# Normalised, gated two-direction scan block over image rows and columns

A Trainium2 kernel in Tile, and a series of changes to it. Each change is traced through the code, then its result is given.

For four images of 128 channels and 96 × 96 pixels, the kernel normalises by groups, projects, applies SiLU and short convolutions, runs a decaying scan, gates the result and adds it to the output. Work runs in phases of six steps of four pairs: `pair` handles the first `LAG` = 6 pairs, `pair_on` the rest with gating six pairs behind, and `tail` drains. TensorE writes the eight PSUM banks of one `psum` tile, ScalarE does SiLU and tanh, VectorE and GpSimd do the scans and sums, and the sync queue carries the loads and stores. A phase's last three steps reuse the SiLU planes and gates of its first three, held in "sil" slots or stored in the DRAM tiles `kept_sil` and `kept`. Tile inserts the semaphores from the tile accesses, while `tc.manual_schedule` names all five engines.

## The inputs

The reference program's inputs, by name, type and shape:

~~~text
x: float32 [4, 128, 96, 96]
L0_conv_in_proj_w: float32 [512, 32]
L0_conv_in_proj_b: float32 [512]
L0_conv_dw_w: float32 [256, 1, 5]
L0_conv_ssm_in_w: float32 [32, 256]
L0_conv_ssm_delta_w: float32 [32, 256]
L0_conv_ssm_delta_b: float32 [32]
L0_conv_ssm_b_w: float32 [32, 256]
L0_conv_ssm_b_b: float32 [32]
L0_conv_ssm_c_w: float32 [32, 256]
L0_conv_ssm_c_b: float32 [32]
L0_conv_ssm_d: float32 [32]
L0_conv_ssm_out_w: float32 [256, 32]
L0_conv_mix_w: float32 [256, 64]
L0_conv_mix_b: float32 [256]
L0_conv_out_proj_w: float32 [128, 256]
L0_conv_out_proj_b: float32 [128]
L0_conv_fuse_w: float32 [128, 512]
L0_conv_fuse_b: float32 [128]
~~~

## The kernel

This version passes the check below. Parts that the changes do not touch are left out, as marked.

~~~python
from contextlib import ExitStack
import concourse.bass as bass
import concourse.tile as tile
from concourse import mybir
from concourse._compat import with_exitstack
from concourse.masks import make_identity
F32 = mybir.dt.float32
I32 = mybir.dt.int32
AF = mybir.ActivationFunctionType
ALU = mybir.AluOpType
P = 128
B, DIM, HH, WW = 4, 128, 96, 96
L = HH * WW
HID, MH, K = 256, 32, 5
GN_GROUPS, GN_EPS = 32, 1e-5
DMIN, DMAX = 0.999, 0.9999
MID, HALF = 0.99945, 0.00044998
PAD = K // 2
R = 4
LN = 16
NS = HH // LN
N = LN * WW // R
M = WW // R
LAG = 6
UB = 8
NP = NS * R
TURN = (1, 2, 3, 0)
# ... lines 28 to 37 left out
):
    nc = tc.nc
    wp = ctx.enter_context(tc.tile_pool(name="weights", bufs=1))
    big = ctx.enter_context(tc.tile_pool(name="big", bufs=1))
    sp = ctx.enter_context(tc.tile_pool(name="stats", bufs=2))
    ps = ctx.enter_context(tc.tile_pool(name="psum", bufs=1, space=bass.MemoryType.PSUM))
    dp = ctx.enter_context(tc.tile_pool(name="kept", bufs=1, space=bass.MemoryType.DRAM))
    acc = big.tile([P, R, HH, M], F32, name="acc")
    accf = acc.rearrange("p r h m -> p (r h m)")
    x_in = [big.tile([P, R, N + 1], F32, name=f"x_in{s}") for s in range(2)]
# ... lines 48 to 71 left out
    NU = len(units)
    psum = ps.tile([P, 8, 512], F32, name="psum")
    SSM, TAPS, PROJ = 0, 0, (4, 5)
    FRONT = (7, 6, 2, 3)
    def bank(i):
        return psum[:, i, :]
    def mm(o, col, lhsT, rhs, start, stop):
        r = slice(32 * col, 32 * col + 32)
        nc.tensor.matmul(o[r, : rhs.shape[-1]], lhsT, rhs, start=start, stop=stop,
                         skip_group_check=True)
    gmeans = wp.tile([P, 2, P], F32, name="gmean")
# ... lines 83 to 97 left out
    gmask = wp.tile([P, 4], F32, name="gmask")
# ... lines 99 to 109 left out
    SC = 384
    NSC = L // SC
    stats, free = {}, [FRONT[1]]
    def stats_of(b):
        if b not in stats:
            stats[b] = sp.tile([P, NSC, 6], F32, tag="bn", name=f"bn_{b}")
        return stats[b]
    def product(o, lhsT, rhs):
        for c in range(4):
            mm(o, c, lhsT[:, 32 * c : 32 * c + 32], rhs, True, True)
    def stats_first(b):
        mv = sp.tile([P, 2], F32, tag="mv", name=f"mv_{b}")
# ... lines 122 to 125 left out
        mean = sp.tile([P, 1], F32, tag="mean", name=f"mean_{b}")
        nc.vector.tensor_copy(mean, pm[:, 0:1])
        dev = sp.tile([P, 1], F32, tag="dev", name=f"dev_{b}")
        nc.vector.tensor_sub(dev, mv[:, 0:1], mean)
        ex = sp.tile([P, 1], F32, tag="ex", name=f"ex_{b}")
        nc.vector.scalar_tensor_tensor(ex, dev, dev, mv[:, 1:2], ALU.mult, ALU.add)
        gm4 = sp.tile([P, 4], F32, tag="gm4", name=f"gm4_{b}")
# ... lines 133 to 137 left out
        var = sp.tile([P, 2], F32, tag="var", name=f"var_{b}")
        nc.vector.tensor_scalar_add(var, pv[:, 0:2], GN_EPS)
        inv = sp.tile([P, 2], F32, tag="inv", name=f"inv_{b}")
        std = sp.tile([P, 2], F32, tag="err", name="std")
# ... lines 142 to 145 left out
        wns = sp.tile([P, 2, P], F32, tag="wn", name=f"wn_{b}")
# ... lines 147 to 149 left out
        bn = sp.tile([P, 8], F32, tag="bnorm", name=f"bnorm_{b}")
# ... lines 151 to 159 left out
    def stats_finish(b):
        mv, mean, dev, ex, gm4, var, inv, err, wns, bn = (
            sp.tile([P] + shape, F32, tag=tag, name=f"{tag}_{b}")
# ... lines 163 to 168 left out
        def newton():
            nc.gpsimd.tensor_mul(err, inv, inv)
            nc.gpsimd.tensor_mul(err, err, var)
            nc.gpsimd.tensor_scalar(err, err, -0.5, 1.5, ALU.mult, ALU.add)
            nc.gpsimd.tensor_mul(inv, inv, err)
        def gather():
            nc.vector.bn_aggr(mv, stats[b].rearrange("p c s -> p (c s)"))
        def means():
            product(pm[:, 0:1], gmean, mv[:, 0:1])
        def spreads():
            nc.vector.tensor_copy(mean, pm[:, 0:1])
            nc.gpsimd.tensor_sub(dev, mv[:, 0:1], mean)
            nc.gpsimd.tensor_mul(ex, dev, dev)
            nc.gpsimd.tensor_add(ex, ex, mv[:, 1:2])
            nc.gpsimd.tensor_scalar(gm4, gmask, mean, None, ALU.mult)
        def variances():
            for e in range(2):
                product(pm[:, e : e + 1], gmeans[:, e, :], ex)
        def guess():
            bits = inv.bitcast(I32)
            nc.vector.tensor_single_scalar(bits, var.bitcast(I32), 1, ALU.logical_shift_right)
            nc.vector.tensor_scalar(bits, bits, -1.0, float(0x5F3759DF), ALU.mult, ALU.add)
            newton()
        def scale_w():
            for e in range(2):
                nc.gpsimd.tensor_scalar(wns[:, e, :], w_in[:, e, :], inv[:, e : e + 1], None, ALU.mult)
        def biases():
            product(pm[:, 0:4], wn, gm4)
            for g in range(4):
                for q in range(R):
                    mm(pm[:, 4 + g : 5 + g], q, wn[0:32, 32 * g : 32 * g + 32], mean[0:32, :], True, True)
        def finish():
            nc.vector.tensor_sub(bn, b_in, pm[:, 0:8])
            nc.gpsimd.tensor_scalar(bn[:, 2:4], bn[:, 2:4], 0.5, None, ALU.mult)
            stats[b] = (wns, bn)
# ... lines 204 to 216 left out
    def half(s):
        return slice(64 * s, 64 * s + 64)
    def fresh(step):
        return step * UB < NU and step % NS < NS // 2
    def load_front(step, s, r, q):
        if fresh(step):
            un = units[step * UB + s]
            nc.sync.dma_start(
                x_in[s][r, q, :], xs[un["b"], un["lay"], r, q, bass.ds(un["st"] * N, N + 1)]
            )
    def gate_at(un):
        return (un["p"] + PAD) % R, (un["p"] + PAD) // R
    def mirror(n):
        if n % NP < NP // 2:
            return None
        st, k = divmod(n % NP, R)
        return (NS - 1 - st) * R + TURN.index(R - 1 - TURN[k])
    def load_gate(i):
        if i < NU and mirror(i // 2) is None:
            un = units[i]
            q, _ = gate_at(un)
            nc.sync.dma_start(
                x_in[un["s"]][half(1 - un["s"]), q, :],
                xs[un["b"], un["lay"], half(1 - un["s"]), q, bass.ds(un["st"] * N, N + 1)],
            )
    def load(src, name, queue=nc.sync):
        t = wp.tile(list(src.shape), F32, tag=name, name=name)
        queue.dma_start(t, src)
        return t
    def load_x(chunks):
        for c, n in chunks:
            nc.sync.dma_start(accf[:, bass.ds(c * SC, n * SC)], xr[b0, :, bass.ds(c * SC, n * SC)])
            for e in range(c, c + n):
                nc.vector.bn_stats(stats_of(b0)[:, e, :], accf[:, bass.ts(e, SC)])
    rp = ctx.enter_context(tc.tile_pool(name="shared", bufs=1))
    def shared():
        return rp.tile([P, 16 * P], F32, tag="shared", name="shared")
    b0 = phases[0][0]
    mid = wp.tile([P, 1], F32, name="mid")
    nc.gpsimd.memset(mid, MID)
    first_table = wp.tile([P, 1], F32, name="first_table")
# ... lines 258 to 261 left out
    w_out_fuse = shared()
    nc.sync.dma_start(w_out_fuse[:, 0 : 2 * HID + 4 * P], fuse)
    w_main = load(main, "main")
    for s in range(2):
# ... lines 266 to 280 left out
    def less_of(p):
        return 1 if p < 2 else 0
    def less_rows(s, p):
        low = 64 * ((less_of(p) + s + 1) % 2)
        return slice(low, low + 64)
    band = wp.tile([P, 2, R, 4, 32], F32, name="band")
    less = wp.tile([P, R, 4, 32], F32, name="less")
    w_fin = wp.tile([P, 4, 2, P], F32, name="w_fin")
    b_fin = wp.tile([P, 1], F32, name="b_fin")
    id32 = wp.tile([P, 32], F32, name="id32")
# ... lines 291 to 312 left out
    wk = ctx.enter_context(tc.tile_pool(name="work", bufs=2))
    gates = [wk.tile([P, 2, 2, N], F32, tag=f"gate{e}", bufs=1, name=f"gate{e}") for e in range(2)]
    kept = [
        [dp.tile([P, 2, 2, N], F32, tag=f"kept{e}_{m}", name=f"kept{e}_{m}") for m in range(NP // 2)]
# ... lines 317 to 320 left out
    for ph in range(0, 2 * B - 2, 2):
        singles = [ph * NP + t for t in range(NP) if t % R > 1]
        places = singles * 2
        if ph == 0:
            places = singles[2:] * 2 + [LAG - 1, NP - 4, NP - 3, NP - 2]
        for c, t in enumerate(sorted(places)):
            chunk_plan.setdefault(t, []).append((ph // 2 + 1, c))
    def chunks_of(t):
        return chunk_plan.get(t, [])
    def load_chunks(t):
        ahead = chunks_of(t - 1) + chunks_of(t) + chunks_of(t + 1)
        for b, c in ahead:
            if (b, c) not in loaded and len(chunks) < 3:
                loaded.add((b, c))
                chunks[b, c] = wk.tile([P, SC], F32, tag="xs", bufs=3, name=f"xs_{b}_{c}")
                nc.sync.dma_start(chunks[b, c], xr[b, :, bass.ts(c, SC)])
    loaded = set()
    def stats_chunks(t):
        for b, c in chunks_of(t):
            if (b, c) not in chunks:
                load_chunks(t)
            nc.vector.bn_stats(stats_of(b)[:, c, :], chunks.pop((b, c)))
    sils = {}
    kept_sil = [
        [dp.tile([P, 2, 2, N + 1], F32, tag=f"sil{e}_{g}", name=f"sil{e}_{g}") for g in range(R)]
        for e in range(2)
    ]
    def front(i, banks):
        for _ in front_parts(i, banks):
            pass
    def front_parts(i, banks, half=False):
        step, g = divmod(i, R)
        if step * UB >= NU:
            return
        st = step % NS
        if st in (NS // 2, NS // 2 + 1):
            sils[step] = sils[step - 1 - 2 * (st - NS // 2)]
        elif st == NS - 1 and g < 3:
            load_silu(step, (g + 1,))
        elif g == 0 and fresh(step):
            sils[step] = wk.tile([P, 2, 2, 4, N + 1], F32, tag="sil", name=f"sil_{step}")
        if fresh(step):
            yield from compute_front(step, g, banks, half)
        if st == 0:
            for j in range(2):
                edges(step, g, j, nc.gpsimd)
        after_front(step, g)
    def edges(step, g, j, engine):
        sil = sils[step]
        if j == 0:
            for s in range(2):
                engine.memset(sil[64 * s : 64 * s + 64, s, 0, g, 0:1], 0.0)
        elif g < 2:
            engine.memset(sil[:, :, 1, g, 0:1], 0.0)
    def after_front(step, g):
        if step % NS == NS - 2:
            for s in range(2):
                load_front(step + 2, s, half(s), slice(g, g + 1))
        elif step % NS < NS - 2:
            if g == R - 1:
                for s in range(2):
                    load_front(step + 1, s, slice(64 * s, 64 * s + 32), slice(0, R))
            for s in range(2):
                load_front(step + 1, s, slice(64 * s + 32, 64 * s + 64), slice(g, g + 1))
        if g == R - 1 and fresh(step):
            keep_lone(step)
        if step and step % NS == 0:
            keep_silu(step, g)
    def keep_silu(step, g):
        nc.sync.dma_start(kept_sil[step // NS % 2][g], sils[step][:, :, :, g, :])
    def load_silu(step, gs):
        if 0 in gs:
            sils[step] = wk.tile([P, 2, 2, 4, N + 1], F32, tag="sil", name=f"sil_{step}")
        for g in gs:
            nc.sync.dma_start(sils[step][:, :, :, g, :], kept_sil[step // NS % 2][g])
    def in_proj(step, g, s, j, bk):
        for c in range(4):
            in_proj_tile(step, g, s, j, bk, c)
    def in_proj_tile(step, g, s, j, bk, c):
        wn = stats[units[step * UB]["b"]][0]
        r = slice(64 * s + 32 * j, 64 * s + 32 * j + 32)
        m, q = (c, g) if j else (g, R - 1 - c if s else c)
        mm(bank(bk), c, wn[r, s, 32 * m : 32 * m + 32], x_in[s][r, q, :], True, True)
    def silu(step, g, s, j, bk):
        bn = stats[units[step * UB]["b"]][1]
        nc.scalar.activation(
            sils[step][:, s, j, g, :],
            bank(bk)[:, : N + 1],
            AF.Silu,
            bias=bn[:, 1:2] if j else bn[:, 4 + g : 5 + g],
        )
    def silu_both(step, g, j, b0):
        bn = stats[units[step * UB]["b"]][1]
        nc.scalar.activation(
            sils[step][:, :, j, g, :],
            psum[:, b0 : b0 + 2, : N + 1],
            AF.Silu,
            bias=bn[:, 1:2] if j else bn[:, 4 + g : 5 + g],
        )
    def compute_front(step, g, banks, half=False):
        parts = [(s, j) for s in range(2) for j in range(2)]
        for s, j in parts:
            in_proj(step, g, s, j, banks[2 * s + j])
        yield
        for s, j in parts:
            silu(step, g, s, j, banks[2 * s + j])
            if half and (s, j) == (0, 1):
                yield
    def gate(bi, s, j, to):
        un = units[bi]
        q, off = gate_at(un)
        r = slice(64 * (1 - s) + 32 * j, 64 * (1 - s) + 32 * j + 32)
        nc.tensor.matmul(bank(to)[:, :N], stats[un["b"]][0][r, s, :], x_in[s][r, q, off : off + N],
                         start=True, stop=True)
    def gate_tile(n, s, j, to, c):
        un = units[2 * n + s]
        q, off = gate_at(un)
        r = slice(64 * (1 - s) + 32 * j, 64 * (1 - s) + 32 * j + 32)
        mm(bank(to), c, stats[un["b"]][0][r, s, bass.ts(c, 32)], x_in[s][r, q, off : off + N],
           True, True)
    turning = (6, 0, 2)
    def ssm(bi, s):
        k = bi - NU + 8 + s
        return turning[k % 3] if bi >= NU - 8 else SSM + 2 * s
    def out_of(bi, s, j):
        z = tbs[bi]
        r = slice(64 * j + 32 * s, 64 * j + 32 * s + 32)
        nc.tensor.matmul(bank(ssm(bi, s) + j)[:, :N], w_so[r, bass.ts(j, P)], z[r, :],
                         start=(bi, s) not in seeded, stop=True, skip_group_check=True)
    def out_tile(bi, s, j, c):
        r = slice(64 * j + 32 * s, 64 * j + 32 * s + 32)
        mm(bank(ssm(bi, s) + j), c, w_so[r, bass.ds(j * P + 32 * c, 32)], tbs[bi][r, :], False, True)
    seeded = set()
    def under(bi, s):
        seeded.add((bi, s))
        nc.scalar.copy(psum[:, ssm(bi, s) : ssm(bi, s) + 2, :N], us[bi][:, s])
    def tanh_one(n, to, s, j, bk):
        bn = stats[units[2 * n]["b"]][1]
        nc.scalar.activation(
            to[:, s, j, :], bank(bk)[:, :N], AF.Tanh, bias=bn[:, 2 + j : 3 + j], scale=0.5
        )
    def tanh_into(n, to, j, source):
        bn = stats[units[2 * n]["b"]][1]
        nc.scalar.activation(to, source, AF.Tanh, bias=bn[:, 2 + j : 3 + j], scale=0.5)
    def keep(n):
        return kept[n // NP % 2][n % NP]
    old_gates = {}
    def tile_of(n):
        return gates[n % 2]
    def load_kept(n):
        m = mirror(n)
        if n % NP < 3 and 1 < n < NU // 2:
            nc.sync.dma_start(tile_of(n), kept[n // NP % 2][n % NP])
        if n < NU // 2 - R and m is not None:
            nc.sync.dma_start(tile_of(n), kept[n // NP % 2][m])
    def load_last(t):
        n = NU // 2 - R
        if t == n:
            lasts.append(wk.tile([P, 2, 2, 4, N + 1], F32, tag="sil", name="last_gates"))
        for e in ((0, 1), (), (2,), (3,))[t - n]:
            old_gates[n + e] = lasts[0][:, :, :, e, :N]
            nc.sync.dma_start(old_gates[n + e], kept[n // NP % 2][mirror(n + e)])
    lasts = []
    def gating(bi, s):
        v = units[bi + s]["v"] = us[bi][:, s]
        m = mirror(bi // 2)
        if m is None:
            g = tile_of(bi // 2)[:, s]
        else:
            g = old_gates.get(bi // 2, tile_of(bi // 2))[:, 1 - s, :, ::-1]
        pz = psum[:, ssm(bi, s) : ssm(bi, s) + 2, :N]
        if (bi, s) not in seeded:
            nc.vector.tensor_add(pz, pz, v)
        nc.vector.scalar_tensor_tensor(v, g, 1.0, pz, ALU.add, ALU.mult)
    us = {}
    def columns(step, sil, k):
        if fresh(step):
            return sil[..., k : k + N]
        return sil[..., 1 - k : 1 - k + N][..., ::-1]
    def blocks(step):
        return [sils[step][:, s if fresh(step) else 1 - s, 0] for s in range(2)]
    def conv(i, banks, alone=False):
        step, p = units[i]["step"], units[i]["p"]
        sil, k, b0 = blocks(step), less_of(p), min(banks)
        for s in range(2):
            for g in range(4):
                mm(bank(b0 + s), g, band[:, s, p, g, :], columns(step, sil[s][:, g, :], 1 - k),
                   True, alone)
    def alone(p):
        return p in (0, R - 1)
    edge_sil = [
        [dp.tile([4, 4, 32, N + 1], F32, tag=f"edge{e}_{st}", name=f"edge{e}_{st}") for st in range(NS // 2)]
# ... lines 513 to 515 left out
    def edge_of(step):
        st = step % NS
        return edge_sil[step // NS % 2][st if fresh(step) else NS - 1 - st]
    def keep_lone(step):
        for e, r in enumerate((slice(96, P), slice(0, 32))):
            for s in range(2):
                nc.sync.dma_start(
                    edge_of(step)[2 * e + s].rearrange("g c n -> c g n"), sils[step][r, s, 0, :, :]
                )
    def load_lone(step):
        lone[step] = wk.tile([P, 4, N + 1], F32, tag="lone", bufs=1, name=f"lone_{step}")
        nc.sync.dma_start(lone[step], edge_of(step).rearrange("a g c n -> (g c) a n"))
    def add_lone(i, banks):
        step, p = units[i]["step"], units[i]["p"]
# ... lines 530 to 534 left out
        nc.vector.scalar_tensor_tensor(
# ... lines 536 to 539 left out
            ALU.mult,
            ALU.add,
        )
    def conv_less(i, banks, copy=True):
        step, p = units[i]["step"], units[i]["p"]
        sil, k, b0 = blocks(step), less_of(p), min(banks)
        for g in range(4):
            for s in range(2):
                r = less_rows(s, p)
                mm(bank(b0 + s), g, less[r, p, g, :], columns(step, sil[s][r, g, :], k),
                   False, True)
        if copy:
            copy_u(i, banks)
    def copy_u(i, banks):
        b0 = min(banks)
        if banks == PROJ:
            for s in range(2):
                nc.scalar.copy(us[i][:, s, 0, :], bank(b0 + s)[:, :N])
        else:
            nc.scalar.copy(us[i][:, :, 0, :], psum[:, b0 : b0 + 2, :N])
    def less_both(i, banks):
        step, p = units[i]["step"], units[i]["p"]
        sil, k = blocks(step), less_of(p)
        for g in range(4):
            for s in range(2):
                r = less_rows(s, p)
                mm(bank(banks[s]), g, less[r, p, g, :], columns(step, sil[s][r, g, :], k), False, True)
    def new_u(i):
        us[i] = wk.tile([P, 2, 2, N], F32, tag="u", bufs=LAG + 2, name=f"u_{units[i]['id']}")
    def taps(i, ks, first=None):
        un = units[i]
        step = un["step"]
        sil = sils[step][:, :, 1] if fresh(step) else sils[step][:, ::-1, 1, ::-1]
        part = psum[:, TAPS : TAPS + 2, :N]
        for k in ks:
            off, q = divmod(un["p"] + k, R)
            src = columns(step, sil[:, :, q, :], off)
            if k == 0 and first:
                first.tensor_scalar_mul(part, src, w_tap[:, 0:1])
            elif k == 0:
                nc.scalar.activation(part, src, AF.Copy, scale=w_tap[:, 0:1])
            else:
                nc.vector.scalar_tensor_tensor(
# ... lines 583 to 586 left out
                    ALU.mult,
                    ALU.add,
                )
    scans, tbs, tms = {}, {}, {}
    qb, qc, qa, qs = (slice(MH * i, MH * (i + 1)) for i in range(4))
    def proj(i, banks, apart=False, between=None):
        step, p = units[i]["step"], units[i]["p"]
        if step not in scans:
            t0 = wk.tile([P, N, R], F32, tag="t0", name=f"t0_{step}")
            scans[step] = t0.rearrange("p n r -> p r n")
        ta = scans[step]
        tb = tbs[i] = wk.tile([P, N], F32, tag="t1", bufs=LAG + 1, name=f"t1_{units[i]['id']}")
# ... lines 599 to 612 left out
        tm = tms[i] = wk.tile([P, N], F32, tag="tm", bufs=1, name=f"tm_{units[i]['id']}")
# ... lines 614 to 626 left out
    def decay(i):
        a = scans[units[i]["step"]][64:P, units[i]["p"], :]
        return (a, tms[i][64:P, :], HALF, MID, ALU.mult, ALU.add)
    def scale_s(i):
        s = tbs[i][0:64, :]
        nc.scalar.activation(s, s, AF.Copy, scale=d_sb[0:64, 0:1])
    def first_tap(i):
        if i < NU:
            taps(i, range(1))
    def scan(step, part):
# ... lines 637 to 645 left out
        nc.vector.tensor_tensor_scan(
            seq[64:P, r], seq[64:P, r], seq[0:64, r], init, ALU.mult, ALU.add
        )
    def outputs(i, copy=nc.gpsimd.tensor_copy, engine=nc.gpsimd, r=slice(0, N)):
        ta, tb, p = scans[units[i]["step"]], tbs[i], units[i]["p"]
        engine.tensor_mul(ta[0:64, p, r], tb[64:P, r], ta[64:P, p, r])
        engine.tensor_add(tb[0:64, r], ta[0:64, p, r], tb[0:64, r])
        if copy:
            copy(tb[64:P, :], tb[0:64, :])
    done, reload = [], []
    def planes(t, at):
        r, lines = at
        return t.rearrange("p (r h m) -> p r h m", r=R, m=M)[:, r, lines, :]
    def send():
        for b, at in done:
            nc.sync.dma_start(planes(out[b], at), planes(accf, at))
            if b + 1 < B:
                reload.append((b + 1, at))
        done.clear()
    def with_bias(bu):
        return bu["order"] == "H" and bu["st"] >= NS // 2
    def accumulate(bu, bk, adder=nc.gpsimd, last=False):
        b, s, p, st = bu["b"], bu["s"], bu["p"], bu["st"]
        py = bank(bk)
        direct, biased = last and (s == 1 or bu["order"] == "H"), with_bias(bu)
        for j in range(2):
            for c in range(4):
# ... lines 673 to 675 left out
        if not direct:
            ys = wk.tile([P, N], F32, tag="ys", bufs=4, name=f"ys_{bu['id']}")
# ... lines 678 to 689 left out
        else:
            part = acc[:, p, bass.ts(st, LN), :]
            y = y.rearrange("p (h m) -> p h m", m=M)
        def add():
            if direct and biased:
                adder.scalar_tensor_tensor(part, y, b_fin, part, ALU.add, ALU.add)
            else:
                adder.tensor_add(part, y, part)
            k = TURN.index(bu["p"])
            if bu["order"] == "H" and bu["st"] >= NS // 2:
                lines = bass.ts(st, LN)
                if b + 1 == B and bu["st"] == NS - 1 and k > 1:
                    done.append((b, (slice(p, p + 1), lines)))
                elif k == 1:
                    done.append((b, (slice(1, 3), lines)))
                elif k == 3:
                    done.append((b, (slice(0, R, 3), lines)))
        return add
    later = {}
    def piece(t, place):
        later.pop((t % NP, place), lambda: None)()
    waiting, held = [], []
    def recurrence(t):
        i, k = 2 * t, t % R
        if k < 2 and 0 <= t // R - 1 < NU // UB:
            scan(t // R - 1, k)
        if 0 <= i - 10 < NU:
            outputs(i - 10)
    def head_banks(t):
        return PROJ if t % 2 or t >= LAG else FRONT[1::-1]
    early = [None]
    def pair(t):
        i = 2 * t
# ... lines 723 to 731 left out
                add_lone(i, banks)
            else:
                conv_less(i, banks, False)
                for s in range(2):
                    nc.vector.tensor_copy(us[i][:, s, 0, :], bank(min(banks) + s)[:, :N])
            first_tap(i + 2)
            front(t + R, FRONT if banks == PROJ else (5, 4, 2, 3))
        recurrence(t)
        stats_chunks(t)
        load_chunks(t + 2)
        proj(i, banks)
        n, s = divmod(t, 2)
        if s == 0:
            early[0] = tile_of(n) if n < 2 else shared()[:, : 4 * N].rearrange(
                "p (s j n) -> p s j n", s=2, j=2
            )
        for j in range(2):
            gate(2 * n, s, j, 2 + j)
        for j in range(2):
            tanh_one(n, early[0], s, j, 2 + j)
        load_gate(2 * n + s + UB)
        for g in {0: (0, 1), 1: (2, 3)}.get(t, ()):
            keep_silu(0, g)
        if s:
            nc.sync.dma_start(kept[0][n], early[0])
        if t > 0:
            s = tbs[i - 2][0:64, :]
            nc.gpsimd.tensor_scalar(s, s, d_sb[0:64, 0:1], None, ALU.mult)
    def pair_on(t):
        i, k, n, end = 2 * t, t % R, t - LAG, NU // 2
        bi, last = 2 * n, t == end - 1
        late = n > 1 and (n - 1) % (NP * 2) == 0
        un = units[i]
        single = alone(un["p"])
        step, g = divmod(t + R, R)
        fronted, gated = fresh(step), None
        if mirror(n + 1) is None and (n + 1) % NP > 2:
            gated = n + 1
            to = tile_of(gated)
        elif t % NP in (17, 18, 19) and t + LAG + 1 < end:
            gated = t + LAG + 1
            shift = t % NP - 17
            if shift == 0:
                early[0] = shared()[:, : 5 * N].rearrange("p (e n) -> p e n", n=N)
            to = early[0]
        banks, w = (PROJ, FRONT[:2]) if fronted else ((6, 7), PROJ)
        adder = (nc.vector, True) if last else ()
        front(t + R, FRONT)
        if k == 0 and un["st"] == NS // 2:
            lone[un["step"]] = lone[un["step"] - 1]
        elif k == 0:
            load_lone(un["step"])
        if not fronted:
            under(bi, 1)
        if k in (1, 3) or late:
            for b, at in reload:
                nc.sync.dma_start(planes(accf, at), planes(xr[b], at))
            reload.clear()
        if t < end - 2:
# ... lines 791 to 801 left out
        if fronted:
            under(bi, 1)
            under(bi, 0)
        for add in held:
            add()
        held.clear()
        def add_next(bk):
            if n:
                add = accumulate(waiting.pop(0), bk, *adder)
                held.append(add) if late or k == R - 1 and not last else add()
        add_next(w[0])
        if not fronted:
            if not single:
                conv_less(i, banks, False)
            under(bi, 0)
            if not single:
                copy_u(i, banks)
        add_next(w[1])
        if fronted:
            if not single:
                conv_less(i, banks)
            if t % NP == 20:
                scale_s(i - 4)
            scale_s(i - 2)
        def gate_of(s, j, bk):
            if gated is not None:
                gate(2 * gated, s, j, bk)
        gate_of(1, 1, 4)
# ... lines 830 to 837 left out
        for s in range(2):
            gating(bi, s)
            if s == 0 and gated is not None:
                for x, y in ((1, 4), (0, 5)):
                    if gated % NP > 2:
                        tanh_one(gated, to, x, 1, y)
                    else:
                        spot = to[:, (1 - x - shift) % 5]
                        tanh_into(gated, spot, 1, bank(y)[:, :N])
                        nc.sync.dma_start(keep(gated)[:, x, 1], spot)
        piece(t, 2)
        first_tap(i + 2)
        if gated is not None:
            if gated % NP > 2:
                both = to[:, :, 0]
            else:
                spot = 2 - shift
                both = to[:, spot : spot + 2]
            tanh_into(gated, both, 0, psum[:, 6:8, :N])
        if un["order"] == "V" and un["b"] + 1 < B and un["st"] == NS - 1 and k == R - 1:
            later.update(stats_finish(un["b"] + 1))
        if gated is not None:
            for s in range(2):
                load_gate(2 * gated + s + UB)
        if t % NP in (14, 15, 16, 17):
            for s in range(2):
                load_gate(2 * (t + 10) + s)
        if gated is not None:
            if gated % NP > 2:
                nc.sync.dma_start(keep(gated), to)
            else:
                nc.sync.dma_start(keep(gated)[:, :, 0], both)
        load_kept(n + 2)
        if last:
            for s in range(2):
                under(bi + 2, s)
            outputs(i - 8, None)
        proj(i, PROJ, not fronted)
        if not late:
# ... lines 877 to 888 left out
    def tail():
        first, end = NU // 2 - LAG, NU // 2
        wait = []
        def ssm_out(n):
            for s in range(2):
                for j in range(2):
                    out_of(2 * n, s, j)
        def z_copy(n):
            nc.scalar.copy(tbs[2 * n][64:P, :], tbs[2 * n][0:64, :])
        def gate_units(n):
            for s in range(2):
                gating(2 * n, s)
                under(2 * n + 2, s)
        def product(n, s, bk):
            if s == 0:
                accumulate(units[2 * n], bk)()
            else:
                wait.append(accumulate(units[2 * n + 1], bk, nc.vector, True))
        def add():
            wait.pop(0)()
            send()
# ... lines 910 to 912 left out
        adds = [accumulate(waiting.pop(0), bk) for bk in (4, 5)]
        scale_s(NU - 2)
        for part in range(2):
            scan(NU // UB - 1, part)
            outputs(2 * first + 4, None, r=bass.ts(part, N // 2))
        ssm_out(first + 1)
        outputs(2 * first + 8, None)
        for held_add in adds:
            held_add()
        gate_units(first + 1)
        outputs(2 * first + 6, None, nc.vector)
        outputs(2 * first + 10, None)
        product(first, 0, 4)
        product(first, 1, 5)
        z_copy(first + 2)
        product(first + 1, 0, 4)
        add()
        ssm_out(first + 2)
        for n in range(first + 2, end - 1):
            gate_units(n)
            z_copy(n + 1)
            product(n - 1, 1, 5)
            add()
            product(n, 0, 4)
            ssm_out(n + 1)
        send()
        last = 2 * (end - 1)
        half = N // 2
        for s in range(2):
            bu = units[last + s]
            v = us[last][:, s]
            g = old_gates[last // 2][:, 1 - s, :, ::-1]
            for e in range(2):
                r = bass.ts(e, half)
                pz = psum[:, ssm(last, s) : ssm(last, s) + 2, r]
                nc.vector.scalar_tensor_tensor(v[:, :, r], g[:, :, r], 1.0, pz, ALU.add, ALU.mult)
        spots = iter((5, 4, 2, 3, 7, 6))
        for i, s, e in ((-2, 1, 0), (-1, 0, 0), (-1, 0, 1), (-2, 1, 1), (-1, 1, 0), (-1, 1, 1)):
            i += NU // 2
            bu = units[2 * i + s]
            r = bass.ts(e, half)
# ... lines 954 to 965 left out
            y = y.rearrange("p (h m) -> p h m", m=M)
            if not with_bias(bu):
                nc.vector.tensor_add(part, y, part)
            else:
                nc.vector.scalar_tensor_tensor(part, y, b_fin, part, ALU.add, ALU.add)
            if s and bu["end"]:
                at = slice(r, r + 1), bass.ds(lines, LN // 2)
            elif e:
                at = slice(r, r + 1), bass.ts(NS - 1 - bu["st"] if s else bu["st"], LN)
            else:
                continue
            nc.sync.dma_start(planes(out[bu["b"]], at), planes(accf, at))
    def start():
        def filler(n):
            nc.tensor.matmul(
                bank(7)[:, :n], accf[:, bass.ds(10 * SC, P)], accf[:, bass.ds(10 * SC, n)],
                start=True, stop=True,
            )
        def outer(d, i, copy):
            for j in range(2):
                nc.tensor.matmul(
                    bank(i)[:, bass.ts(j, P)], w_out[:, bass.ts(j, P)], w_fuse[:, d, :],
                    start=True, stop=True,
                )
            copy(w_of[:, d].rearrange("p j c -> p (j c)"), bank(i)[:, : 2 * P])
        def inner(ds, i):
            for n, (d, j) in enumerate((d, j) for d in ds for j in range(2)):
                nc.tensor.matmul(
                    bank(i)[:, bass.ts(n, P)], w_mix[:, j, :], w_of[:, d, j, :],
                    start=n == 0, stop=True, skip_group_check=True,
                )
            to = w_fin[:, ds[0] : ds[-1] + 1].rearrange("p d j c -> p (d j c)")
            nc.vector.tensor_scalar_mul(to, bank(i), 0.5)
        pieces = stats_first(b0)
        for n in (512, 512, 512):
            filler(n)
        next(pieces)
        for n in (512, 512):
            filler(n)
        next(pieces)
        outer(0, 0, nc.scalar.copy)
        outer(1, 1, nc.scalar.copy)
        next(pieces)
        outer(2, 4, nc.scalar.copy)
        next(pieces)
        outer(3, 5, nc.vector.tensor_copy)
        filler(128)
        for _ in pieces:
            pass
        sils[0] = wk.tile([P, 2, 2, 4, N + 1], F32, tag="sil", name="sil_0")
        banks = ((2, 3), (6, 7), (0, 1), (4, 5)), ((2, 3), (6, 7), (4, 5), (2, 3))
        def burst(j, g):
            for s in range(2):
                in_proj(0, g, s, j, banks[j][TURN.index(g) if j else g][s])
        def silus(j, g):
            for s in range(2):
                silu(0, g, s, j, banks[j][TURN.index(g) if j else g][s])
            edges(0, g, j, nc.vector)
        def load_rows(j, r):
            for s in range(2):
                load_front(1, s, slice(64 * s + 32 * j, 64 * s + 32 * j + 32), r)
        for g in range(R):
            burst(0, g)
        silus(0, 0)
        burst(1, TURN[0])
        silus(0, 1)
        burst(1, TURN[1])
        silus(0, 2)
        inner((0, 1), 0)
        inner((2, 3), 1)
        for w in (w_of, w_fuse):
# ... lines 1037 to 1063 left out
    with tc.manual_schedule(
        engines={
            nc.tensor.engine, nc.vector.engine, nc.scalar.engine, nc.gpsimd.engine, nc.sync.engine
        }
    ):
        start()
        for t in range(LAG):
            pair(t)
        for t in range(LAG, NU // 2):
            pair_on(t)
        tail()
_NAMES = ["xr", "xs", "small", "fuse", "main"]
def kernel(**inputs):
# ... lines 1077 to 1081 left out
    def halves(wT):
        return wT.reshape(2, P, -1).transpose(1, 0, 2)
    seq_h = x.reshape(B, DIM, L)
    seq_v = x.transpose(0, 1, 3, 2).reshape(B, DIM, L)
# ... lines 1086 to 1095 left out
    small = [
# ... lines 1097 to 1100 left out
        np.tile(v["in_proj_b"][:P].reshape(4, 32).T, (R, 1)),
# ... lines 1102 to 1104 left out
        np.tile(v["ssm_d"], 4),
# ... lines 1106 to 1111 left out
    main = [
# ... lines 1113 to 1119 left out
        np.tile(v["ssm_out_w"].T, (4, 1)),
# ... lines 1121 to 1131 left out
    for name in _NAMES:
        a = np.ascontiguousarray(laid[name])
        arrays[f"in_{name}"] = a
        args.append(
            nc.dram_tensor(
# ... lines 1137 to 1139 left out
    res = nc.dram_tensor("out_0", (B, DIM, L), F32, kind="ExternalOutput").ap()
# ... lines 1141 to 1146 left out
~~~

## The check

Each version is built for the chip and then run in the instruction-level simulator with its race detector on. The run must end, and the outputs must be finite and agree with the reference within bounds. A version can fail by a data race (a PSUM bank conflict among them), a semaphore race, a deadlock, NaN or inf, wrong values, a read of memory that it has not written, or a refusal by the build. The simulator fills memory that was never written with NaN and refuses most reads of bytes that still belong to an earlier tile. Tile gives a tile its slot at its first write; tiles of one tag take their slots in the order in which the code first writes them, while other ready work may be reordered; a deadlock over slots is found when the kernel is built.

## Change 1, to the kernel above

~~~diff
--- before.py
+++ after.py
@@ -750,10 +750,12 @@
         for j in range(2):
             tanh_one(n, early[0], s, j, 2 + j)
         load_gate(2 * n + s + UB)
-        for g in {0: (0, 1), 1: (2, 3)}.get(t, ()):
+        if n == 2 and s:
+            nc.sync.dma_start(keep(n), early[0])
+        for g in {0: (0,), 1: (1,), 4: (2, 3)}.get(t, ()):
             keep_silu(0, g)
-        if s:
-            nc.sync.dma_start(kept[0][n], early[0])
+        if t > 3:
+            nc.sync.dma_start(keep(t - 4), tile_of(t - 4))
         if t > 0:
             s = tbs[i - 2][0:64, :]
             nc.gpsimd.tensor_scalar(s, s, d_sb[0:64, 0:1], None, ALU.mult)
~~~

In `pair`, the change stores the gates of `tile_of(0)` and `tile_of(1)` at t = 4 and 5, and spreads the `keep_silu(0, g)` stores over t = 0, 1 and 4. Two things are to be checked: whether `gates[0]` and `gates[1]` still hold those gates when stored, and whether `sil_0` can release its slot to `sil_2`, first written by `front` in `pair(4)`, with `keep_silu(0, 2)` issued after it.

`tanh_one` fills `gates[0]` at t = 0 and 1 and `gates[1]` at t = 2 and 3; from t = 4 `early[0]` is a `shared()` view. The next write into either is `load_kept(2)` in `pair_on(6)`, after the stores at t = 4 and 5. The first place holds.

Tag "sil" has two slots. `sil_1` serves pairs 4 to 7. `sil_0` served pairs 0 to 3, but `keep_silu(0, 2)` and `keep_silu(0, 3)` must still read it at t = 4. On the sync queue, whose code order `tc.manual_schedule` keeps, they stand behind `load_gate(12)`. Units 4 and 12 are each in the third pair of their step, so p = `TURN[2]` = 3 and q = 1: that load overwrites the half of `x_in[0]` which `gate(4, 0, j, 2 + j)` reads, and waits for it.

Those matmuls write banks 2 and 3, so they wait for the s = 1 `silu` calls of `front(8)`, which read these banks into `sil_2`. `sil_2` waits for `sil_0`'s slot, `sil_0` for two stores, the stores for the load, the load for `gate`, and `gate` for `sil_2`. The circle is closed.

Verdict: it deadlocks.

Result: the version deadlocked.

~~~text
DeadlockException: Deadlock detected!
Tile sil_2_737 (needed by I-754, InstActivation from kernel.py::406) is waiting for a slot of tag 'sil' of pool 'work' (bufs=2); all of that tag's slots are held by sil_0_291, sil_1_439.
If the tiles on a line above must be live at the same time, raise bufs= for their tag or give some of them another tag.
  line 1143, in kernel: with tile.TileContext(nc) as tc:
~~~

## Change 2, to the kernel above

~~~diff
--- before.py
+++ after.py
@@ -341,6 +341,9 @@
                 load_chunks(t)
             nc.vector.bn_stats(stats_of(b)[:, c, :], chunks.pop((b, c)))
     sils = {}
+    def new_sil(of):
+        t = wk.tile([P, 4, 2, 2, N + 1], F32, tag="sil", name=f"sil_{of}")
+        return t.rearrange("p g s j n -> p s j g n")
     kept_sil = [
         [dp.tile([P, 2, 2, N + 1], F32, tag=f"sil{e}_{g}", name=f"sil{e}_{g}") for g in range(R)]
         for e in range(2)
@@ -358,7 +361,7 @@
         elif st == NS - 1 and g < 3:
             load_silu(step, (g + 1,))
         elif g == 0 and fresh(step):
-            sils[step] = wk.tile([P, 2, 2, 4, N + 1], F32, tag="sil", name=f"sil_{step}")
+            sils[step] = new_sil(step)
         if fresh(step):
             yield from compute_front(step, g, banks, half)
         if st == 0:
@@ -390,7 +393,7 @@
         nc.sync.dma_start(kept_sil[step // NS % 2][g], sils[step][:, :, :, g, :])
     def load_silu(step, gs):
         if 0 in gs:
-            sils[step] = wk.tile([P, 2, 2, 4, N + 1], F32, tag="sil", name=f"sil_{step}")
+            sils[step] = new_sil(step)
         for g in gs:
             nc.sync.dma_start(sils[step][:, :, :, g, :], kept_sil[step // NS % 2][g])
     def in_proj(step, g, s, j, bk):
@@ -476,7 +479,7 @@
     def load_last(t):
         n = NU // 2 - R
         if t == n:
-            lasts.append(wk.tile([P, 2, 2, 4, N + 1], F32, tag="sil", name="last_gates"))
+            lasts.append(new_sil("last"))
         for e in ((0, 1), (), (2,), (3,))[t - n]:
             old_gates[n + e] = lasts[0][:, :, :, e, :N]
             nc.sync.dma_start(old_gates[n + e], kept[n // NP % 2][mirror(n + e)])
@@ -750,10 +753,12 @@
         for j in range(2):
             tanh_one(n, early[0], s, j, 2 + j)
         load_gate(2 * n + s + UB)
+        if n == 2 and s:
+            nc.sync.dma_start(keep(n), early[0])
         for g in {0: (0, 1), 1: (2, 3)}.get(t, ()):
             keep_silu(0, g)
-        if s:
-            nc.sync.dma_start(kept[0][n], early[0])
+        if t > 3:
+            nc.sync.dma_start(keep(t - 4), tile_of(t - 4))
         if t > 0:
             s = tbs[i - 2][0:64, :]
             nc.gpsimd.tensor_scalar(s, s, d_sb[0:64, 0:1], None, ALU.mult)
@@ -1012,7 +1017,7 @@
         filler(128)
         for _ in pieces:
             pass
-        sils[0] = wk.tile([P, 2, 2, 4, N + 1], F32, tag="sil", name="sil_0")
+        sils[0] = new_sil(0)
         banks = ((2, 3), (6, 7), (0, 1), (4, 5)), ((2, 3), (6, 7), (4, 5), (2, 3))
         def burst(j, g):
             for s in range(2):
~~~

The change allocates every "sil" tile through `new_sil`, plane-major in g behind a view in the old index order, and stores the gates of `tile_of(0)` and `tile_of(1)` at t = 4 and 5. Two things are to be checked: whether every access through the `new_sil` view names the same elements as before, and whether `gates[0]` and `gates[1]` stay unchanged until their stores to `kept` read them.

`new_sil` allocates `[P, 4, 2, 2, N + 1]` and returns it as `p s j g n`, with sizes 128, 2, 2, 4, 385. Index (s, j, g, n) lands at 1540g + 770s + 385j + n, which covers 0 to 6159 once each. All four allocations, in `start`, `front_parts`, `load_silu` and `load_last`, use it, with tag "sil" and 24640 bytes per partition as for the old shape. Writers such as `sils[step][:, s, j, g, :]` and readers such as `sils[step][:, ::-1, 1, ::-1]` index the view in that order, p stays first and n stays innermost. Every access names the same element.

`tanh_one` writes `gates[0]` at t = 0 and 1 and `gates[1]` at t = 2 and 3; at t = 4 `early[0]` becomes a `shared()` view. The stores read `tile_of(0)` at t = 4 and `tile_of(1)` at t = 5. The next writers are `load_kept(2)` into `gates[0]` in `pair_on(6)` and `tanh_one` for pair 3 into `gates[1]` in `pair_on(8)`. Tile makes both wait for the stores, so the gates are unchanged.

Verdict: it passes the check.

Result: the version passed the check.

## Change 3, to the kernel above

~~~diff
--- before.py
+++ after.py
@@ -750,10 +750,12 @@
         for j in range(2):
             tanh_one(n, early[0], s, j, 2 + j)
         load_gate(2 * n + s + UB)
+        if n == 2 and s:
+            nc.sync.dma_start(keep(n), early[0])
         for g in {0: (0, 1), 1: (2, 3)}.get(t, ()):
             keep_silu(0, g)
-        if s:
-            nc.sync.dma_start(kept[0][n], early[0])
+        if t > 3:
+            nc.sync.dma_start(keep(t - 4), tile_of(t - 4))
         if t > 0:
             s = tbs[i - 2][0:64, :]
             nc.gpsimd.tensor_scalar(s, s, d_sb[0:64, 0:1], None, ALU.mult)
~~~

The change moves the stores of the gates of pairs 0 and 1 in `pair` to t = 4 and 5, reading `tile_of(t - 4)`, and keeps pair 2's store from `early[0]` at t = 5. Two things are to be checked: whether `gates[0]` and `gates[1]` hold those gates unchanged until the stores read them, and whether all three `kept[0]` tiles are written before `load_kept` reads them.

`early[0]` is `tile_of(0)` at t = 0 and 1 and `tile_of(1)` at t = 2 and 3, so `tanh_one` has filled all four planes of `gates[0]` and `gates[1]` by the end of `pair(3)`. At t = 4 and 5 it writes a `shared()` view instead. The stores read `tile_of(0)` at t = 4 and `tile_of(1)` at t = 5. The next writes are `load_kept(2)` into `gates[0]` in `pair_on(6)` and the tanh of pair 3 into `gates[1]` in `pair_on(8)`; Tile holds each behind the store that reads the same tile. The gates are unchanged when read.

`kept[0][0]` is stored at t = 4, and `kept[0][2]` and `kept[0][1]` at t = 5, the former after both halves of pair 2. `load_kept` reads index 2 in `pair_on(6)`; the mirrors of pairs 20, 21 and 23 read indices 1, 0 and 2 in `pair_on(24)`, `pair_on(25)` and `pair_on(27)`. The Trainium skill, "DMA: Bandwidth & Descriptors", says one queue does not order a DMA that reads what an earlier one wrote; a completion wait does. `kept` consists of tiles, so Tile sets that wait.

Verdict: it passes the check.

Result: the version passed the check.
